# A change to a kernel

A Trainium2 kernel in raw Bass. Each change is traced through the code before it is run; then its result is given, and at the end why.

## The inputs

The reference program's inputs, by name, type and shape:

~~~text
L0_attn_x: float32 [32, 512, 256]
L0_attn_decay_logit: float32 [256]
L0_attn_W: float32 [256, 256]
L0_attn_b: float32 [256]
L0_attn_conv_w: float32 [256, 1, 5]
L0_attn_conv_b: float32 [256]
L0_ffn_Wp1: float32 [256, 128]
L0_ffn_bp1: float32 [128]
L0_ffn_Wp2: float32 [128, 8]
L0_ffn_bp2: float32 [8]
L0_ffn_W1: float32 [8, 256, 512]
L0_ffn_b1: float32 [8, 512]
L0_ffn_W2: float32 [8, 512, 256]
L0_ffn_b2: float32 [8, 256]
L0_ffn_Wo: float32 [256, 256]
L0_ffn_bo: float32 [256]
L0_c: float32 [32, 256]
L0_wmod: float32 [256, 1536]
~~~

## The kernel

This version passes the check below. Lines that stand in the diff are not repeated here, as marked.

~~~python
import concourse.bass as bass
from concourse import mybir
from contextlib import ExitStack
def adaln_attention_ffn_kernel(nc, x, decay_logit, W, b, conv_w, conv_b, Wp1, bp1, Wp2, bp2,
                               W1, b1, W2, b2, Wo, bo, c_in, wmod, out):
    f32 = mybir.dt.float32
    f32r = mybir.dt.float32r
    u32 = mybir.dt.uint32
    ALU = mybir.AluOpType
    ACT = mybir.ActivationFunctionType
    P = 128
    B, T, D = x.shape
    E, _, F = W1.shape
    NAV = Wp1.shape[1]
    TAPS = conv_w.shape[2]
    PAD = (TAPS - 1) // 2
    TT = T // P
    DC = D // P
# ... lines 19 to 30 stand in the diff
    def tok(dram):
        return dram.rearrange("(t p) d -> p t d", p=P)
    with ExitStack() as ctx:
        def sb(name, shape, dt=f32):
            return ctx.enter_context(nc.sbuf_tensor(name, shape, dt))
        def bank(name):
            return ctx.enter_context(nc.psum_tensor(name, [P, 512], f32))
# ... lines 38 to 43 stand in the diff
        fresh = sb("fresh", [P, DC])
        w_nat = sb("w_nat", [P, DC, D])
        mixT = sb("mixT", [P, DC, D])
        taps = sb("taps", [P, DC, TAPS])
        bias_b = sb("bias_b", [P, DC])
        bias_c = sb("bias_c", [P, DC])
        bias_bc = sb("bias_bc", [P, DC])
        wp1 = sb("wp1", [P, DC, NAV])
        bp1_sb = sb("bp1_sb", [P, 1])
        wp2 = sb("wp2", [P, E])
        bp2_sb = sb("bp2_sb", [1, E])
        wo = sb("wo", [P, DC, D])
        b1_all = sb("b1_all", [P, E, FC])
        b2_all = sb("b2_all", [P, DC, E])
        bo_all = sb("bo_all", [E, D])
        c_nat = sb("c_nat", [B, D])
        silu_cT = sb("silu_cT", [P, DC, B])
        wmod_sb = sb("wmod_sb", [P, DC, 6 * D])
        mods = sb("mods", [P, B, MODS])
        gate_raw = sb("gate_raw", [P, DC, B])
        gate_sign = sb("gate_sign", [P, DC, B])
        gate_size = sb("gate_size", [P, DC, B])
        gate = sb("gate", [P, DC, B])
        gb_raw = sb("gb_raw", [B, D])
        gb_sign = sb("gb_sign", [B, D])
        gb_size = sb("gb_size", [B, D])
        gb_rows = sb("gb_rows", [B, D])
# ... lines 71 to 79 stand in the diff
        x_sb = sb("x_sb", [P, 2, TT, D])
        modc = sb("modc", [P, 2, MODS])
        st1 = sb("st1", [P, TT, 6])
        mv1 = sb("mv1", [P, TT, 2])
        ve1 = sb("ve1", [P, TT])
        rstd1 = sb("rstd1", [P, TT])
        mr1 = sb("mr1", [P, TT])
        nmr1 = sb("nmr1", [P, TT])
        xn1 = sb("xn1", [P, TT, D])
        h = sb("h", [P, DC, T + 2 * PAD])
        S = sb("S", [P, DC, T])
        r1T = sb("r1T", [P, DC, T])
        x1 = sb("x1", [P, 2, TT, D])
        st2 = sb("st2", [P, TT, 6])
        mv2 = sb("mv2", [P, TT, 2])
        ve2 = sb("ve2", [P, TT])
        rstd2 = sb("rstd2", [P, TT])
# ... lines 97 to 111 stand in the diff
        TR = [bank("TR0"), bank("TR1")]
        U = [bank("U0"), bank("U1")]
        Q = [bank("Q0"), bank("Q1")]
        s_setup = sem("s_setup")
        s_wmod = sem("s_wmod")
        s_w2 = [sem("s_w2a"), sem("s_w2b")]
        s_pool_const = sem("s_pool_const")
        s_pe_setup = sem("s_pe_setup")
# ... lines 120 to 133 stand in the diff
        stats1_ready = sem("stats1_ready")
        pool_rstd1 = sem("pool_rstd1")
        norm1_ready = sem("norm1_ready")
        xn1_ready = sem("xn1_ready")
        t1_done = sem("t1_done")
        h_ready = sem("h_ready")
        S_ready = sem("S_ready")
        mix_done = sem("mix_done")
        conv_step = sem("conv_step")
        conv_done = sem("conv_done")
        r1_ready = sem("r1_ready")
        t2_done = sem("t2_done")
        x1_ready = sem("x1_ready")
        dve_st2 = sem("dve_st2")
        stats2_ready = sem("stats2_ready")
        pool_rstd2 = sem("pool_rstd2")
        norm2_ready = sem("norm2_ready")
        xn2_ready = sem("xn2_ready")
        t3_done = sem("t3_done")
        hid_ready = sem("hid_ready")
        r_nav = sem("r_nav")
        nav_ready = sem("nav_ready")
        r_logits = sem("r_logits")
# ... lines 157 to 176 stand in the diff
                slot(2 * m + 1, m, 1)
            for i in range(B - 4, B + 1):
                slot(i, i // 2, i % 2)
        def inside(i, off):
            return not isinstance(i, int) or 0 <= i + off < B
        block = ctx.enter_context(nc.Block())
        @block.sync
        def _(sp):
            def load_x(i, half, par):
                wait(sp, x1_ready, 2 * (i - 1))
                sp.dma_start(x_sb[:, par], tok(x[bass.ds(i, 1)].rearrange("o t d -> (o t) d"))).then_inc(x_loaded[par], 16)
            load_x(0, 0, 0)
            load_x(1, 0, 1)
            small = [(decay[:, :], decay_logit.rearrange("(c p) -> p c", p=P)),
                     (w_nat[:, :, :], W.rearrange("(c p) d -> p c d", p=P)),
                     (c_nat[:, :], c_in),
                     (taps[:, :, :], conv_w.rearrange("(c p) o k -> p c (o k)", p=P)),
                     (bias_b[:, :], b.rearrange("(c p) -> p c", p=P)),
                     (bias_c[:, :], conv_b.rearrange("(c p) -> p c", p=P)),
                     (wp1[:, :, :], Wp1.rearrange("(c p) n -> p c n", p=P)),
                     (bp1_sb[:, :], bp1.rearrange("(p o) -> p o", o=1)),
                     (wp2[:, :], Wp2),
                     (bp2_sb[:, :], bp2.rearrange("(o e) -> o e", o=1)),
                     (wo[:, :, :], Wo.rearrange("(c p) d -> p c d", p=P)),
                     (bo_all[:, :], bo.rearrange("(o d) -> o d", o=1).to_broadcast([E, D]))]
            with nc.allow_non_contiguous_dma(reason="small vectors onto partitions"):
                for dst, src in small:
                    sp.dma_start(dst, src).then_inc(s_setup, 16)
                for e in range(E):
                    sp.dma_start(b1_all[:, e, :], b1[e].rearrange("(c p) -> p c", p=P)).then_inc(s_setup, 16)
# ... lines 207 to 226 stand in the diff
                    sp.wait_ge(s_setup, SETUP_LOADED)
# ... lines 228 to 236 stand in the diff
                if inside(i, -1):
                    for k in range(HB):
                        sp.wait_ge(o_ready, HB * (i - 1) + k + 1)
                        ts = slice(k * TPB, (k + 1) * TPB)
                        sp.dma_start(tok(out[bass.ds(i - 1, 1)].rearrange("o t d -> (o t) d"))[:, ts], o_sb[:, 1 - par, ts]).then_inc(stored[1 - par], 16)
                if inside(i, 3) and inside(i, 1):
                    load_x(i + 3, half + 1, 1 - par)
            slots(sp, slot)
            for q in stored:
                sp.wait_ge(q, 16 * HB * B // 2)
        @block.gpsimd
        def _(pool):
            nc.gpsimd.memset(ident[:, :], 0.0).then_inc(s_pool_const, 1)
            nc.gpsimd.memset(eps_t[:, :], EPS).then_inc(s_pool_const, 1)
            nc.gpsimd.memset(minus_half[:, :], -0.5).then_inc(s_pool_const, 1)
            nc.gpsimd.memset(minus_one[:, :], -1.0).then_inc(s_pool_const, 1)
            nc.gpsimd.memset(ones_r[:, :].bitcast(f32), 1.0).then_inc(s_pool_const, 1)
            nc.gpsimd.memset(beta_w[:, :, :].bitcast(f32), 0.0).then_inc(s_pool_const, 1)
            nc.gpsimd.memset(h[:, :, :], 0.0).then_inc(s_pool_const, 1)
            pool.wait_ge(s_pool_const, 7)
            nc.gpsimd.affine_select(out=ident[:, :], in_=ident[:, :], compare_op=ALU.not_equal, fill=1.0,
                                    base=0, pattern=[[-1, P]], channel_multiplier=1).then_inc(s_pool_const, 1)
            def norm_scale(b_, stats_ready, consumed, mv, ve, rstd, mr, nmr, steps, ready):
                pool.wait_ge(stats_ready, b_ + 1)
                wait(pool, consumed, TT * b_)
                nc.gpsimd.tensor_tensor(ve[:, :], mv[:, :, 1], eps_t[:, :], ALU.add).then_inc(steps, 1)
                pool.wait_ge(steps, 3 * b_ + 1)
                nc.gpsimd.tensor_tensor(rstd[:, :], ve[:, :], minus_half[:, :], ALU.pow).then_inc(steps, 1)
                pool.wait_ge(steps, 3 * b_ + 2)
                nc.gpsimd.tensor_tensor(mr[:, :], mv[:, :, 0], rstd[:, :], ALU.mult).then_inc(steps, 1)
# ... lines 267 to 276 stand in the diff
            act.wait_ge(s_setup, SETUP_LOADED)
            nc.scalar.activation(keep[:, :], decay[:, :], ACT.Sigmoid).then_inc(s_act_setup, 1)
            act.wait_ge(s_pe_setup, 1)
            for c in range(DC):
                nc.scalar.activation(silu_cT[:, c], Y[0][:, c * B:(c + 1) * B], ACT.Silu).then_inc(s_act_setup, 1)
            act.wait_ge(s_dve_setup, 1)
            act.wait_ge(s_pe_setup, 2)
# ... lines 284 to 300 stand in the diff
                for j in range(TT):
                    nc.scalar.activation(dst[:, j], src[:, j], ACT.Identity, bias=nmr[:, j:j + 1],
# ... lines 303 to 308 stand in the diff
                if inside(i, 1):
                    wait(act, t2_done, HB * (i + 1))
                    for c in range(DC):
                        act.wait_ge(conv_done, DC * (i + 1) + c + 1)
# ... lines 313 to 342 stand in the diff
            step = [0]
            def done(ins):
                ins.then_inc(s_dve_setup, 1)
                step[0] += 1
                return step[0]
            dve.wait_ge(s_act_setup, 1)
            done(nc.vector.tensor_scalar(fresh[:, :], keep[:, :], -1.0, 1.0, ALU.mult, ALU.add))
            dve.wait_ge(s_setup, SETUP_LOADED)
            n = done(nc.vector.tensor_tensor(bias_bc[:, :], bias_b[:, :], bias_c[:, :], ALU.add))
            dve.wait_ge(s_pe_setup, 3)
            view = TR[0][:, 0:5 * DC * B].rearrange("p (g c r) -> p g c r", g=5, c=DC)
            m4 = mods[:, :, :].rearrange("p r (g c) -> p g c r", c=DC)
            done(nc.vector.tensor_copy(m4[:, SA // DC], view[:, 0]))
            done(nc.vector.tensor_scalar_add(m4[:, CA // DC], view[:, 1], 1.0))
            done(nc.vector.tensor_copy(m4[:, SB // DC], view[:, 3]))
            done(nc.vector.tensor_scalar_add(m4[:, CB // DC], view[:, 4], 1.0))
            n = done(nc.vector.tensor_copy(gate_raw[:, :, :], view[:, 2]))
            dve.wait_ge(s_dve_setup, n)
            done(nc.vector.tensor_scalar(gate_sign[:, :, :], gate_raw[:, :, :], 0.0, 2.0, ALU.is_ge, ALU.mult))
            n = done(nc.vector.scalar_tensor_tensor(out=gate_size[:, :, :], in0=gate_raw[:, :, :], scalar=-1.0, in1=gate_raw[:, :, :], op0=ALU.mult, op1=ALU.max))
            dve.wait_ge(s_dve_setup, n)
            n = done(nc.vector.tensor_scalar_max(gate_size[:, :, :], gate_size[:, :, :], GATE_MIN))
            dve.wait_ge(s_dve_setup, n)
            n = done(nc.vector.scalar_tensor_tensor(out=gate[:, :, :], in0=gate_sign[:, :, :], scalar=-1.0,
                                                    in1=gate_size[:, :, :], op0=ALU.add, op1=ALU.mult))
            dve.wait_ge(s_pe_setup, 4)
            n = done(nc.vector.tensor_copy(gb_raw[:, :], TR[1][0:B, 0:D]))
            dve.wait_ge(s_dve_setup, n)
            done(nc.vector.tensor_scalar(gb_sign[:, :], gb_raw[:, :], 0.0, 2.0, ALU.is_ge, ALU.mult))
            n = done(nc.vector.scalar_tensor_tensor(out=gb_size[:, :], in0=gb_raw[:, :], scalar=-1.0, in1=gb_raw[:, :], op0=ALU.mult, op1=ALU.max))
            dve.wait_ge(s_dve_setup, n)
            n = done(nc.vector.tensor_scalar_max(gb_size[:, :], gb_size[:, :], GATE_MIN))
            dve.wait_ge(s_dve_setup, n)
            n = done(nc.vector.scalar_tensor_tensor(out=gb_rows[:, :], in0=gb_sign[:, :], scalar=-1.0,
                                                    in1=gb_size[:, :], op0=ALU.add, op1=ALU.mult))
            assert n == GATES_DONE
            for c in range(DC):
                done(nc.vector.tensor_copy(mods[:, :, GA + c], gate[:, c, :]))
                n = done(nc.vector.tensor_scalar(mods[:, :, GAB + c], gate[:, c, :], bias_bc[:, c:c + 1], None, ALU.mult))
            dve.wait_ge(s_pe_setup, 5)
            n = done(nc.vector.tensor_tensor(beta[:, :], U[0][0:E, 0:D], bo_all[:, :], ALU.add))
            dve.wait_ge(s_dve_setup, n)
            n = done(nc.vector.tensor_scalar_mul(beta3[:, :], beta[:, :], OUT_SCALE))
            dve.wait_ge(s_dve_setup, n)
            n = done(nc.vector.tensor_copy(beta_parts[:, 0, :], beta3[:, :]))
            dve.wait_ge(s_dve_setup, n)
# ... lines 389 to 399 stand in the diff
                        if k == 0:
                            dve.wait_ge(mix_done, DC * b_ + c + 1)
                        else:
                            dve.wait_ge(conv_step, (TAPS - 1) * DC * b_ + DC * (k - 1) + c + 1)
                        ins = nc.vector.scalar_tensor_tensor(out=Y[c][:, :], in0=h[:, c, k:k + T], scalar=taps[:, c, k:k + 1],
                                                             in1=Y[c][:, :], op0=ALU.mult, op1=ALU.add)
                        ins.then_inc(conv_step if k < TAPS - 1 else conv_done, 1)
            def router(b_, par):
                dve.wait_ge(r_logits, b_ + 1)
                nc.vector.tensor_tensor(logits[:, :], TR[0][0:1, 8:8 + E], bp2_sb[:, :], ALU.add).then_inc(dve_router, 1)
                count = snapped(dve, 2 * b_ + 1)
                dve.wait_ge(s_pool_const, 8)
                dve.wait_ge(dve_router, count)
                nc.vector.max(top8[:, :], logits[:, :]).then_inc(dve_router, 1)
                count = snapped(dve, 2 * b_ + 2)
                dve.wait_ge(s_pool_const, 8)
                dve.wait_ge(dve_router, count)
                nc.vector.max_index(sel8[:, par], top8[:, :], logits[:, :]).then_inc(sel_ready, 1)
            def residual2(b_, half, par):
                for k in range(HB):
                    ts = slice(k * TPB, (k + 1) * TPB)
                    if k == 0:
                        dve.wait_ge(gb_loaded[par], 16 * (half + 1))
                        wait(dve, stored[par], 16 * HB * half)
                    dve.wait_ge(down_done, HB * b_ + k + 1)
                    nc.vector.tensor_tensor(o_sb[:, par, ts], Q[k][:, :].rearrange("p (t d) -> p t d", d=D),
# ... lines 426 to 434 stand in the diff
                used, full = snapped(dve, b_), snapped(dve, TT * (b_ + 1))
                dve.wait_ge(s_pool_const, 8)
                wait(dve, norm1_ready, used)
                dve.wait_ge(dve_st1, full)
                for j in range(TT):
                    ins = nc.vector.bn_aggr(mv1[:, j], st1[:, j])
                ins.then_inc(stats1_ready, 1)
            def residual1(b_, par):
                wait(dve, o_ready, HB * (b_ - 1))
                for k in range(HB):
                    ts = slice(k * TPB, (k + 1) * TPB)
                    dve.wait_ge(t2_done, HB * b_ + k + 1)
                    nc.vector.tensor_tensor(x1[:, par, ts], x_sb[:, par, ts], TR[k][:, :].rearrange("p (t d) -> p t d", d=D),
                                            ALU.add).then_inc(x1_ready, 1)
                for j in range(TT):
                    dve.wait_ge(x1_ready, HB * b_ + j // TPB + 1)
                    nc.vector.bn_stats(st2[:, j], x1[:, par, j]).then_inc(dve_st2, 1)
                used, full = snapped(dve, b_), snapped(dve, TT * (b_ + 1))
                dve.wait_ge(s_pool_const, 8)
                wait(dve, norm2_ready, used)
                dve.wait_ge(dve_st2, full)
                for j in range(TT):
                    ins = nc.vector.bn_aggr(mv2[:, j], st2[:, j])
                ins.then_inc(stats2_ready, 1)
            def scan(b_):
                wait(dve, mix_done, DC * b_)
                for c in range(DC):
                    dve.wait_ge(h_ready, DC * b_ + c + 1)
                    nc.vector.tensor_tensor_scan(S[:, c], keep[:, c:c + 1].to_broadcast([P, T]), h[:, c, PAD:PAD + T],
# ... lines 464 to 481 stand in the diff
            mm = nc.tensor.matmul
            pe.wait_ge(s_pool_const, 8)
            pe.wait_ge(s_setup, SETUP_LOADED)
            for c in range(DC):
                ins = nc.tensor.transpose(Y[0][:, c * B:(c + 1) * B], c_nat[:, c * P:(c + 1) * P], ident[0:B, 0:B])
            ins.then_inc(s_pe_setup, 1)
            for d in range(DC):
                for e in range(DC):
                    ins = nc.tensor.transpose(Y[1][:, d * D + e * P:d * D + (e + 1) * P], w_nat[:, e, d * P:(d + 1) * P], ident[:, :])
            ins.then_inc(s_pe_setup, 1)
            pe.wait_ge(s_act_setup, 1 + DC)
            pe.wait_ge(s_wmod, 16)
            for g in range(5):
                for d in range(DC):
                    col = (g * DC + d) * B
                    for c in range(DC):
                        ins = mm(TR[0][:, col:col + B], wmod_sb[:, c, g * D + d * P:g * D + (d + 1) * P], silu_cT[:, c],
                                 start=(c == 0), stop=(c == DC - 1))
            ins.then_inc(s_pe_setup, 1)
            for c in range(DC):
                ins = mm(TR[1][0:B, 0:D], silu_cT[:, c], wmod_sb[:, c, 5 * D:6 * D], start=(c == 0), stop=(c == DC - 1))
            ins.then_inc(s_pe_setup, 1)
            for c in range(DC):
# ... lines 505 to 528 stand in the diff
                    tj = slice(j * P, (j + 1) * P)
# ... lines 530 to 561 stand in the diff
                    for k in range(HB):
                        for t in range(TPB):
                            j = k * TPB + t
                            for c in range(DC):
                                ins = nc.tensor.transpose(TR[k][:, t * D + c * P:t * D + (c + 1) * P],
                                                          r1T[:, c, j * P:(j + 1) * P], ident[:, :])
                        ins.then_inc(t2_done, 1)
                if inside(i, 2):
# ... lines 570 to 589 stand in the diff
_INS = ['L0_attn_x', 'L0_attn_decay_logit', 'L0_attn_W', 'L0_attn_b', 'L0_attn_conv_w', 'L0_attn_conv_b',
        'L0_ffn_Wp1', 'L0_ffn_bp1', 'L0_ffn_Wp2', 'L0_ffn_bp2', 'L0_ffn_W1', 'L0_ffn_b1', 'L0_ffn_W2', 'L0_ffn_b2',
        'L0_ffn_Wo', 'L0_ffn_bo', 'L0_c', 'L0_wmod']
_OUTS = [((32, 512, 256), 'float32')]
def kernel(**inputs):
    import numpy as _np
    import concourse.bacc as _bacc
    from concourse import mybir as _mybir
    from concourse.bass_utils import run_bass_kernel_spmd as _run
    nc = _bacc.Bacc("TRN2", target_bir_lowering=False, num_devices=1)
    arrays, args = {}, []
    for name in _INS:
        a = _np.ascontiguousarray(inputs[name])
        arrays[f"in_{name}_dram"] = a
        args.append(nc.dram_tensor(f"in_{name}_dram", a.shape, _mybir.dt.from_np(a.dtype), kind="ExternalInput").ap())
    for i, (shape, dtype) in enumerate(_OUTS):
        dt = _mybir.dt.from_np(_np.dtype(dtype))
        args.append(nc.dram_tensor(f"out_{i}_dram", shape, dt, kind="ExternalOutput").ap())
    adaln_attention_ffn_kernel(nc, *args)
    r = _run(nc, [arrays], core_ids=[0])
    got = tuple(r.results[0][f"out_{i}_dram"] for i in range(len(_OUTS)))
    return got[0]
~~~

## The check

Each version is built for the chip and then run in the instruction-level simulator with its race detector on. The run must end, and the outputs must be finite and agree with the reference within bounds. A version can fail by a data race, a semaphore race, a deadlock, NaN or inf, wrong values, a read of memory that it has not written, or a refusal by the build. The simulator fills memory that was never written with NaN and refuses most reads of bytes that still belong to an earlier tile. The race detector takes semaphore waits and drains, with what follows from them, as order. Queue order serves between TensorE's matmuls and transposes, except in the row-tile case below; on another engine it does not order a compute instruction's write after an earlier compute instruction's read, whatever the distance. It also counts as data races, when nothing orders them, two engines on one PSUM bank and 32-partition quadrant, reads included; two matmuls from different row tiles of one tiling mode into one bank and quadrant; and two Pool instructions in which different Q7 cores both read or both write the same 16 partitions, the cores being counted from each operand's start partition. A wait on an engine's compute instruction covers its earlier compute instructions. Most reads of SBUF or PSUM bytes last written under another tensor's name are refused, padding included.

## Change 1, to the kernel above

~~~diff
--- before.py
+++ after.py
@@ -19,12 +19,16 @@
     FC = F // P
     TPB = 512 // D
     HB = TT // TPB
+    GP = 2
     EPS = 1e-5
     OUT_SCALE = 0.3
     GATE_MIN = 0.25
     CA, SA, GA, GAB, CB, SB = (DC * n for n in range(6))
     MODS = 6 * DC
-    PACK = FC * D + FC
+    UP = DC * F
+    DOWN = FC * D
+    PACK = 2 * DOWN + FC
+    up_table = nc.dram_tensor("up_table", (E, P, 2 * UP), f32, kind="Internal").ap()
     down_table = nc.dram_tensor("down_table", (E, P, PACK), f32, kind="Internal").ap()
     beta_table = nc.dram_tensor("beta_table", (E, 2, D), f32, kind="Internal").ap()
     gate_table = nc.dram_tensor("gate_table", (B, D), f32, kind="Internal").ap()
@@ -38,6 +42,7 @@
         def sem(name):
             return ctx.enter_context(nc.semaphore(name))
         ident = sb("ident", [P, P])
+        ident_r = sb("ident_r", [P, P], f32r)
         ones_r = sb("ones_r", [P, P], f32r)
         decay = sb("decay", [P, DC])
         keep = sb("keep", [P, DC])
@@ -71,9 +76,9 @@
         beta = sb("beta", [E, D])
         beta3 = sb("beta3", [E, D])
         beta_parts = sb("beta_parts", [E, 2, D], f32r)
+        w1_nat = sb("w1_nat", [P, 2, UP])
         w2_nat = sb("w2_nat", [P, 2, FC, D])
-        w2T = sb("w2T", [P, 2, DC, F])
-        pack = sb("pack", [P, 2, PACK])
+        w2T = sb("w2T", [P, DC, F])
         eps_t = sb("eps_t", [P, TT])
         minus_half = sb("minus_half", [P, TT])
         minus_one = sb("minus_one", [P, TT])
@@ -97,15 +102,19 @@
         mr2 = sb("mr2", [P, TT])
         nmr2 = sb("nmr2", [P, TT])
         xn2 = sb("xn2", [P, TT, D])
-        hid = sb("hid", [P, 2, DC, T])
+        hid = sb("hid", [P, DC, T])
+        hid_hi = sb("hid_hi", [P, 2, DC, T], f32r)
+        hid_lo = sb("hid_lo", [P, 2, DC, T], f32r)
         nav = sb("nav", [P, 1])
         logits = sb("logits", [1, E])
         top8 = sb("top8", [1, 8])
         sel8 = sb("sel8", [1, 2, 8], u32)
-        up_w = sb("up_w", [P, 2, DC, F])
-        down_w = sb("down_w", [P, 2, PACK])
+        up_w = sb("up_w", [P, 2, 2 * UP], f32r)
+        down_w = sb("down_w", [P, 2, PACK], f32r)
         beta_w = sb("beta_w", [P, 2, D], f32r)
-        hg = sb("hg", [P, FC, T])
+        g = sb("g", [P, FC, T])
+        g_hi = sb("g_hi", [P, FC, T], f32r)
+        g_lo = sb("g_lo", [P, FC, T], f32r)
         gb_bc = sb("gb_bc", [P, 2, D])
         o_sb = sb("o_sb", [P, 2, TT, D])
         Y = [bank("Y0"), bank("Y1")]
@@ -120,14 +129,20 @@
         s_act_setup = sem("s_act_setup")
         s_dve_setup = sem("s_dve_setup")
         s_tables = sem("s_tables")
+        s_w1 = [sem("s_w1a"), sem("s_w1b")]
+        s_ident_r = sem("s_ident_r")
         s_w2T_mm = sem("s_w2T_mm")
         s_w2T_cp = sem("s_w2T_cp")
         s_comb = sem("s_comb")
-        s_pack = sem("s_pack")
-        s_packed_out = [sem("s_packed_a"), sem("s_packed_b")]
+        s_up_hi = sem("s_up_hi")
+        s_up_lo = sem("s_up_lo")
+        s_down_hi = sem("s_down_hi")
+        s_down_lo = sem("s_down_lo")
+        s_saved = [sem("s_saved0"), sem("s_saved1")]
         x_loaded = [sem("x_loaded0"), sem("x_loaded1")]
         gb_loaded = [sem("gb_loaded0"), sem("gb_loaded1")]
-        w_loaded = [sem("w_loaded0"), sem("w_loaded1")]
+        up_loaded = [sem("up_loaded0"), sem("up_loaded1")]
+        down_loaded = [sem("down_loaded0"), sem("down_loaded1")]
         stored = [sem("stored0"), sem("stored1")]
         modc_ready = sem("modc_ready")
         dve_st1 = sem("dve_st1")
@@ -157,20 +172,29 @@
         dve_router = sem("dve_router")
         sel_ready = sem("sel_ready")
         up_done = sem("up_done")
-        gelu_ready = sem("gelu_ready")
+        gelu_out = sem("gelu_out")
+        g_hi_ready = sem("g_hi_ready")
+        g_lo_ready = sem("g_lo_ready")
+        g_lo_dve = sem("g_lo_dve")
+        hid_hi_ready = sem("hid_hi_ready")
+        hid_lo_ready = sem("hid_lo_ready")
         down_done = sem("down_done")
         scaled = sem("scaled")
         o_ready = sem("o_ready")
         SETUP_LOADED = 16 * (12 + E + DC)
         GATES_DONE = 16
         SETUP_STEPS = GATES_DONE + 2 * DC + 4
+        EXPERTS_AT = {(-3, "start"): (0, 1, 2), (-2, "middle"): (3,), (-2, "end"): (4,),
+                      (-1, "start"): (5,), (-1, "middle"): (6,), (-1, "end"): (7,)}
+        def experts_at(i, place):
+            return EXPERTS_AT.get((i, place), ()) if isinstance(i, int) else ()
         def wait(eng, s, v):
             if not isinstance(v, int) or v > 0:
                 eng.wait_ge(s, v)
         def snapped(eng, v):
             return v if isinstance(v, int) else eng.snap(eng.to_reg(v), min_val=0, max_val=4096)
         def slots(eng, slot):
-            for i in range(-2, 4):
+            for i in range(-3, 4):
                 slot(i, i // 2, i % 2)
             with eng.Fori(2, B // 2 - 2) as m:
                 slot(2 * m, m, 0)
@@ -207,20 +231,27 @@
                 for c in range(DC):
                     sp.dma_start(b2_all[:, c, :], b2[:, c * P:(c + 1) * P].rearrange("e p -> p e")).then_inc(s_setup, 16)
             sp.dma_start(wmod_sb[:, :, :], wmod.rearrange("(c p) n -> p c n", p=P)).then_inc(s_wmod, 16)
-            for e in range(E):
-                wait(sp, s_w2T_mm, e - 1)
-                sp.dma_start(w2_nat[:, e % 2], W2[e].rearrange("(c p) d -> p c d", p=P)).then_inc(s_w2[e % 2], 16)
+            for e in range(E + 1):
+                if e < E:
+                    wait(sp, s_w2T_mm, e - 1)
+                    sp.dma_start(w2_nat[:, e % 2], W2[e].rearrange("(c p) d -> p c d", p=P)).then_inc(s_w2[e % 2], 16)
+                    wait(sp, s_up_lo, e - 1)
+                    sp.dma_start(w1_nat[:, e % 2].rearrange("p (c f) -> p c f", c=DC),
+                                 W1[e].rearrange("(c p) f -> p c f", p=P)).then_inc(s_w1[e % 2], 16)
                 if e >= 1:
-                    wait(sp, s_pack, e * 2)
-                    sp.dma_start(down_table[e - 1], pack[:, (e - 1) % 2]).then_inc(s_packed_out[(e - 1) % 2], 16)
-            wait(sp, s_pack, E * 2)
-            sp.dma_start(down_table[E - 1], pack[:, (E - 1) % 2]).then_inc(s_packed_out[(E - 1) % 2], 16)
+                    q = (e - 1) % 2
+                    sp.wait_ge(s_up_lo, e)
+                    sp.dma_start(up_table[e - 1], up_w[:, q].bitcast(f32)).then_inc(s_saved[q], 16)
+                    sp.wait_ge(s_down_lo, 2 * e)
+                    sp.dma_start(down_table[e - 1, :, 0:2 * DOWN], down_w[:, q, 0:2 * DOWN].bitcast(f32)).then_inc(s_saved[q], 16)
+            with nc.allow_non_contiguous_dma(reason="up biases behind the down weights"):
+                sp.dma_start(down_table[:, :, 2 * DOWN:PACK].rearrange("e p f -> p e f"), b1_all[:, :, :]).then_inc(s_tables, 16)
             sp.wait_ge(s_dve_setup, SETUP_STEPS)
             sp.dma_start(gate_table, gb_rows[:, :]).then_inc(s_tables, 16)
             sp.dma_start(beta_table, beta_parts[:, :, :].bitcast(f32)).then_inc(s_tables, 16)
-            sp.wait_ge(s_tables, 32)
-            for q in s_packed_out:
-                sp.wait_ge(q, 16 * E // 2)
+            sp.wait_ge(s_tables, 48)
+            for q in s_saved:
+                sp.wait_ge(q, 16 * E)
             def slot(i, half, par):
                 if inside(i, 0):
                     used, chosen = snapped(sp, HB * (i - 1)), snapped(sp, i + 1)
@@ -228,9 +259,9 @@
                     wait(sp, down_done, used)
                     sp.wait_ge(sel_ready, chosen)
                     e = sp.value_load(sel8[0:1, par, 0:1], min_val=0, max_val=E - 1)
-                    sp.dma_start(up_w[:, par], W1[bass.ds(e, 1)].rearrange("o (c p) f -> p (o c) f", p=P)).then_inc(w_loaded[par], 16)
-                    sp.dma_start(down_w[:, par], down_table[bass.ds(e, 1)].rearrange("o p n -> p (o n)")).then_inc(w_loaded[par], 16)
-                    sp.dma_start(beta_w[0:2, par].bitcast(f32), beta_table[bass.ds(e, 1)].rearrange("o k d -> (o k) d")).then_inc(w_loaded[par], 16)
+                    sp.dma_start(up_w[:, par].bitcast(f32), up_table[bass.ds(e, 1)].rearrange("o p n -> p (o n)")).then_inc(up_loaded[par], 16)
+                    sp.dma_start(down_w[:, par].bitcast(f32), down_table[bass.ds(e, 1)].rearrange("o p n -> p (o n)")).then_inc(down_loaded[par], 16)
+                    sp.dma_start(beta_w[0:2, par].bitcast(f32), beta_table[bass.ds(e, 1)].rearrange("o k d -> (o k) d")).then_inc(down_loaded[par], 16)
                 if inside(i, 1):
                     wait(sp, scaled, HB * i)
                     sp.dma_start(gb_bc[:, 1 - par], gate_table[bass.ds(i + 1, 1)].to_broadcast([P, D])).then_inc(gb_loaded[1 - par], 16)
@@ -267,10 +298,27 @@
                 pool.wait_ge(steps, 3 * b_ + 3)
                 nc.gpsimd.tensor_tensor(nmr[:, :], mr[:, :], minus_one[:, :], ALU.mult).then_inc(ready, 1)
             def slot(i, half, par):
-                if inside(i, 2):
-                    norm_scale(i + 2, stats1_ready, xn1_ready, mv1, ve1, rstd1, mr1, nmr1, pool_rstd1, norm1_ready)
+                opp = 1 - par
+                if inside(i, 0):
+                    wait(pool, down_done, HB * (i - 1))
+                    for c in range(DC):
+                        pool.wait_ge(hid_hi_ready, DC * i + c + 1)
+                        nc.gpsimd.tensor_tensor(hid_lo[:, par, c], hid[:, c], hid_hi[:, par, c].bitcast(f32),
+                                                ALU.subtract).then_inc(hid_lo_ready, 1)
+                def g_low(f):
+                    pool.wait_ge(g_hi_ready, FC * i + f + 1)
+                    nc.gpsimd.tensor_tensor(g_lo[:, f], g[:, f], g_hi[:, f].bitcast(f32), ALU.subtract).then_inc(g_lo_ready, 1)
+                if inside(i, 0):
+                    wait(pool, down_done, HB * i)
+                    for f in range(GP // 2):
+                        g_low(f)
                 if inside(i, 1):
                     norm_scale(i + 1, stats2_ready, xn2_ready, mv2, ve2, rstd2, mr2, nmr2, pool_rstd2, norm2_ready)
+                if inside(i, 0):
+                    for f in range(GP // 2, GP):
+                        g_low(f)
+                if inside(i, 3):
+                    norm_scale(i + 3, stats1_ready, xn1_ready, mv1, ve1, rstd1, mr1, nmr1, pool_rstd1, norm1_ready)
             slots(pool, slot)
         @block.scalar
         def _(act):
@@ -284,17 +332,14 @@
             for c in range(DC):
                 nc.scalar.activation(mixT[:, c], Y[1][:, c * D:(c + 1) * D], ACT.Copy,
                                      scale=fresh[:, c:c + 1]).then_inc(s_act_setup, 1)
-            for e in range(E):
+            def expert(e):
+                act.wait_ge(s_w1[e % 2], 16 * (e // 2 + 1))
+                wait(act, s_saved[e % 2], 32 * (e // 2))
+                nc.scalar.copy(up_w[:, e % 2, 0:UP], w1_nat[:, e % 2]).then_inc(s_up_hi, 1)
                 for k in range(2):
                     act.wait_ge(s_comb, 2 * e + k + 1)
-                    if e >= 2 and k == 0:
-                        act.wait_ge(s_packed_out[e % 2], 16 * (e // 2))
-                    n = FC // 2 * D
-                    ins = nc.scalar.activation(pack[:, e % 2, k * n:(k + 1) * n], Q[k][:, :], ACT.Copy, scale=OUT_SCALE)
-                    if k == 0:
-                        ins.then_inc(s_pack, 1)
-                    else:
-                        nc.scalar.copy(pack[:, e % 2, FC * D:], b1_all[:, e, :]).then_inc(s_pack, 1)
+                    nc.scalar.activation(down_w[:, e % 2, k * DOWN // 2:(k + 1) * DOWN // 2], Q[k][:, :], ACT.Copy,
+                                         scale=OUT_SCALE).then_inc(s_down_hi, 1)
             def normalise(b_, src, dst, rstd, nmr, scale_ready, used, ready):
                 act.wait_ge(scale_ready, b_ + 1)
                 wait(act, used, DC * b_)
@@ -303,6 +348,8 @@
                                          scale=rstd[:, j:j + 1]).then_inc(ready, 1)
             def slot(i, half, par):
                 opp = 1 - par
+                for e in experts_at(i, "start"):
+                    expert(e)
                 if inside(i, 0):
                     act.wait_ge(r_nav, i + 1)
                     nc.scalar.activation(nav[:, :], TR[0][:, 0:1], ACT.Gelu, bias=bp1_sb[:, 0:1]).then_inc(nav_ready, 1)
@@ -313,30 +360,44 @@
                         nc.scalar.activation(r1T[:, c], Y[c][:, :], ACT.Identity, bias=modc[:, opp, GAB + c:GAB + c + 1],
                                              scale=modc[:, opp, GA + c:GA + c + 1]).then_inc(r1_ready, 1)
                 if inside(i, 2):
-                    normalise(i + 2, x_sb[:, par], xn1, rstd1, nmr1, norm1_ready, t1_done, xn1_ready)
                     wait(act, conv_done, DC * (i + 2))
                     act.wait_ge(modc_ready, i + 3)
                     for c in range(DC):
                         act.wait_ge(t1_done, DC * (i + 2) + c + 1)
                         nc.scalar.activation(h[:, c, PAD:PAD + T], Y[c][:, :], ACT.Identity, bias=modc[:, par, SA + c:SA + c + 1],
                                              scale=modc[:, par, CA + c:CA + c + 1]).then_inc(h_ready, 1)
+                for e in experts_at(i, "middle"):
+                    expert(e)
                 def gelus(f0, f1):
                     for f in range(f0, f1):
                         act.wait_ge(up_done, FC * i + f + 1)
-                        nc.scalar.activation(hg[:, f], U[f % 2][:, :], ACT.Gelu,
-                                             bias=down_w[:, par, FC * D + f:FC * D + f + 1]).then_inc(gelu_ready, 1)
-                if inside(i, 0):
+                        nc.scalar.activation(g[:, f], U[f % 2][:, :], ACT.Gelu,
+                                             bias=down_w[:, par, 2 * DOWN + f:2 * DOWN + f + 1].bitcast(f32)).then_inc(gelu_out, 1)
+                        act.wait_ge(gelu_out, FC * i + f + 1)
+                        nc.scalar.copy(g_hi[:, f], g[:, f]).then_inc(g_hi_ready, 1)
+                if inside(i, 0):
+                    act.wait_ge(down_loaded[par], 32 * (half + 1))
                     wait(act, down_done, HB * i)
                     gelus(0, FC // 2)
                 if inside(i, 1):
                     normalise(i + 1, x1[:, opp], xn2, rstd2, nmr2, norm2_ready, t3_done, xn2_ready)
                 if inside(i, 0):
                     gelus(FC // 2, FC)
-                if inside(i, 1):
+                if inside(i, 3):
+                    normalise(i + 3, x_sb[:, opp], xn1, rstd1, nmr1, norm1_ready, t1_done, xn1_ready)
+                for e in experts_at(i, "end"):
+                    expert(e)
+                if inside(i, 1):
+                    wait(act, hid_lo_ready, DC * (i + 1))
+                    wait(act, r_nav, i + 1)
+                    wait(act, down_done, HB * i)
                     for c in range(DC):
                         act.wait_ge(t3_done, DC * (i + 1) + c + 1)
-                        nc.scalar.activation(hid[:, opp, c], TR[c][:, :], ACT.Identity, bias=modc[:, opp, SB + c:SB + c + 1],
+                        nc.scalar.activation(hid[:, c], TR[c][:, :], ACT.Identity, bias=modc[:, opp, SB + c:SB + c + 1],
                                              scale=modc[:, opp, CB + c:CB + c + 1]).then_inc(hid_ready, 1)
+                    for c in range(DC):
+                        act.wait_ge(hid_ready, DC * (i + 1) + c + 1)
+                        nc.scalar.copy(hid_hi[:, opp, c], hid[:, c]).then_inc(hid_hi_ready, 1)
             slots(act, slot)
         @block.vector
         def _(dve):
@@ -389,11 +450,23 @@
             n = done(nc.vector.tensor_tensor(beta_parts[:, 1, :], beta3[:, :], beta_parts[:, 0, :].bitcast(f32), ALU.subtract))
             dve.wait_ge(s_dve_setup, n)
             assert n == SETUP_STEPS
-            for e in range(E):
+            nc.vector.tensor_copy(ident_r[:, :], ident[:, :]).then_inc(s_ident_r, 1)
+            def down_low(e):
+                for k in range(2):
+                    cols = slice(k * DOWN // 2, (k + 1) * DOWN // 2)
+                    dve.wait_ge(s_down_hi, 2 * e + k + 1)
+                    nc.vector.scalar_tensor_tensor(out=down_w[:, e % 2, DOWN + cols.start:DOWN + cols.stop], in0=Q[k][:, :],
+                                                   scalar=OUT_SCALE, in1=down_w[:, e % 2, cols].bitcast(f32),
+                                                   op0=ALU.mult, op1=ALU.subtract).then_inc(s_down_lo, 1)
+            def expert(e):
                 dve.wait_ge(s_w2T_mm, e + 1)
-                wait(dve, s_comb, 2 * (e - 1))
+                wait(dve, s_comb, 2 * e)
                 for c in range(DC):
-                    nc.vector.tensor_copy(w2T[:, e % 2, c], Y[c][:, :]).then_inc(s_w2T_cp, 1)
+                    nc.vector.tensor_copy(w2T[:, c], U[c][:, :]).then_inc(s_w2T_cp, 1)
+                dve.wait_ge(s_up_hi, e + 1)
+                nc.vector.tensor_tensor(up_w[:, e % 2, UP:2 * UP], w1_nat[:, e % 2], up_w[:, e % 2, 0:UP].bitcast(f32),
+                                        ALU.subtract).then_inc(s_up_lo, 1)
+                down_low(e)
             def conv(b_):
                 for k in range(TAPS):
                     for c in range(DC):
@@ -426,9 +499,10 @@
                                             gb_bc[:, par:par + 1].to_broadcast([P, TPB, D]), ALU.mult).then_inc(scaled, 1)
                     dve.wait_ge(scaled, HB * b_ + k + 1)
                     nc.vector.tensor_tensor(o_sb[:, par, ts], o_sb[:, par, ts], x1[:, par, ts], ALU.add).then_inc(o_ready, 1)
-            def stats1(b_, half, par):
+            def modulation(b_, par):
                 wait(dve, hid_ready, DC * (b_ - 1))
                 nc.vector.tensor_copy(modc[:, par:par + 1, :], mods[:, bass.ds(b_, 1), :]).then_inc(modc_ready, 1)
+            def stats1(b_, half, par):
                 dve.wait_ge(x_loaded[par], 16 * (half + 1))
                 for j in range(TT):
                     nc.vector.bn_stats(st1[:, j], x_sb[:, par, j]).then_inc(dve_st1, 1)
@@ -464,18 +538,31 @@
                                                  0.0, ALU.mult, ALU.add).then_inc(S_ready, 1)
             def slot(i, half, par):
                 opp = 1 - par
+                for e in experts_at(i, "start"):
+                    expert(e)
                 if inside(i, 1):
                     conv(i + 1)
                 if inside(i, 0):
                     router(i, par)
                 if inside(i, 2):
-                    stats1(i + 2, half + 1, par)
+                    modulation(i + 2, par)
                 if inside(i, -1):
                     residual2(i - 1, half - 1 if par == 0 else half, opp)
                 if inside(i, 1):
                     residual1(i + 1, opp)
+                for e in experts_at(i, "middle"):
+                    expert(e)
                 if inside(i, 2):
                     scan(i + 2)
+                if inside(i, 3):
+                    stats1(i + 3, half + 2 if par else half + 1, opp)
+                if inside(i, 0):
+                    wait(dve, down_done, HB * i)
+                    for f in range(GP, FC):
+                        dve.wait_ge(g_hi_ready, FC * i + f + 1)
+                        nc.vector.tensor_tensor(g_lo[:, f], g[:, f], g_hi[:, f].bitcast(f32), ALU.subtract).then_inc(g_lo_dve, 1)
+                for e in experts_at(i, "end"):
+                    expert(e)
             slots(dve, slot)
         @block.tensor
         def _(pe):
@@ -505,24 +592,28 @@
                 ins = mm(U[0][0:E, 0:D], b2_all[:, c], wo[:, c], start=(c == 0), stop=(c == DC - 1))
             ins.then_inc(s_pe_setup, 1)
             pe.wait_ge(s_act_setup, 1 + 2 * DC)
-            for e in range(E):
+            pe.wait_ge(s_dve_setup, SETUP_STEPS)
+            pe.wait_ge(s_ident_r, 1)
+            def expert(e):
                 pe.wait_ge(s_w2[e % 2], 16 * (e // 2 + 1))
                 wait(pe, s_w2T_cp, DC * e)
                 for c in range(DC):
                     for f in range(FC):
-                        ins = nc.tensor.transpose(Y[c][:, f * P:(f + 1) * P], w2_nat[:, e % 2, f, c * P:(c + 1) * P], ident[:, :])
+                        ins = nc.tensor.transpose(U[c][:, f * P:(f + 1) * P], w2_nat[:, e % 2, f, c * P:(c + 1) * P], ident[:, :])
                 ins.then_inc(s_w2T_mm, 1)
                 pe.wait_ge(s_w2T_cp, DC * (e + 1))
-                wait(pe, s_pack, 2 * e)
+                wait(pe, s_down_lo, 2 * e)
                 for k in range(2):
                     for f in range(FC // 2):
                         fk = k * FC // 2 + f
                         for c in range(DC):
-                            ins = mm(Q[k][:, f * D:(f + 1) * D], w2T[:, e % 2, c, fk * P:(fk + 1) * P], wo[:, c],
+                            ins = mm(Q[k][:, f * D:(f + 1) * D], w2T[:, c, fk * P:(fk + 1) * P], wo[:, c],
                                      start=(c == 0), stop=(c == DC - 1))
                     ins.then_inc(s_comb, 1)
-            pe.wait_ge(s_pack, 2 * E)
-            pe.wait_ge(s_dve_setup, SETUP_STEPS)
+            def three(out_, w_hi, w_lo, m_hi, m_lo, start, stop):
+                mm(out_, w_lo, m_hi, start=start, stop=False)
+                mm(out_, w_hi, m_lo, start=False, stop=False)
+                return mm(out_, w_hi, m_hi, start=False, stop=stop)
             def down(b_, par, k):
                 for t in range(TPB):
                     j = k * TPB + t
@@ -530,32 +621,32 @@
                     cols = Q[k][:, t * D:(t + 1) * D]
                     mm(cols, ones_r[:, :], beta_w[:, par], start=True, stop=False)
                     for c in range(DC):
-                        mm(Q[k][:, t * D + c * P:t * D + (c + 1) * P], hid[:, par, c, tj], ident[:, :], start=False, stop=False)
+                        for part in (hid_lo, hid_hi):
+                            mm(Q[k][:, t * D + c * P:t * D + (c + 1) * P], part[:, par, c, tj], ident_r[:, :], start=False, stop=False)
                     for f in range(FC):
-                        ins = mm(cols, hg[:, f, tj], down_w[:, par, f * D:(f + 1) * D], start=False, stop=(f == FC - 1))
+                        ins = three(cols, g_hi[:, f, tj], g_lo[:, f, tj], down_w[:, par, f * D:(f + 1) * D],
+                                    down_w[:, par, DOWN + f * D:DOWN + (f + 1) * D], False, f == FC - 1)
                 ins.then_inc(down_done, 1)
             def slot(i, half, par):
                 opp = 1 - par
-                if inside(i, 1):
-                    pe.wait_ge(S_ready, DC * (i + 2))
-                    for e in range(DC):
-                        for d in range(DC):
-                            ins = mm(Y[e][:, :], mixT[:, d, e * P:(e + 1) * P], S[:, d], start=(d == 0), stop=(d == DC - 1))
-                        ins.then_inc(mix_done, 1)
+                for e in experts_at(i, "start"):
+                    expert(e)
+                if inside(i, -1):
+                    pe.wait_ge(down_loaded[opp], 32 * (half if par == 0 else half + 1))
+                    pe.wait_ge(g_lo_ready, GP * i)
+                    pe.wait_ge(g_lo_dve, (FC - GP) * i)
+                    wait(pe, scaled, HB * (i - 1))
+                    down(i - 1, opp, 0)
                 if inside(i, 0):
                     pe.wait_ge(hid_ready, DC * (i + 1))
                     for c in range(DC):
-                        ins = mm(TR[0][:, 0:1], wp1[:, c], hid[:, par, c, T - 1:T], start=(c == 0), stop=(c == DC - 1))
+                        ins = mm(TR[0][:, 0:1], wp1[:, c], hid[:, c, T - 1:T], start=(c == 0), stop=(c == DC - 1))
                     ins.then_inc(r_nav, 1)
                 if inside(i, -1):
-                    pe.wait_ge(gelu_ready, FC * i)
-                    wait(pe, scaled, HB * (i - 2) + HB)
-                    down(i - 1, opp, 0)
+                    down(i - 1, opp, 1)
                 if inside(i, 0):
                     pe.wait_ge(nav_ready, i + 1)
                     mm(TR[0][0:1, 8:8 + E], nav[:, :], wp2[:, :], start=True, stop=True).then_inc(r_logits, 1)
-                if inside(i, -1):
-                    down(i - 1, opp, 1)
                 if inside(i, 1):
                     wait(pe, sel_ready, i + 1)
                     pe.wait_ge(r1_ready, DC * (i + 2))
@@ -570,20 +661,35 @@
                     wait(pe, r1_ready, DC * (i + 2))
                     for c in range(DC):
                         for j in range(TT):
-                            pe.wait_ge(xn1_ready, TT * (i + 2) + j + 1)
+                            if c == 0:
+                                pe.wait_ge(xn1_ready, TT * (i + 2) + j + 1)
                             ins = nc.tensor.transpose(Y[c][:, j * P:(j + 1) * P], xn1[:, j, c * P:(c + 1) * P], ident[:, :])
                         ins.then_inc(t1_done, 1)
-                if inside(i, 0):
-                    pe.wait_ge(w_loaded[par], 48 * (half + 1))
+                for e in experts_at(i, "middle"):
+                    expert(e)
+                if inside(i, 0):
+                    pe.wait_ge(up_loaded[par], 16 * (half + 1))
+                    pe.wait_ge(hid_lo_ready, DC * (i + 1))
                     for f in range(FC):
-                        wait(pe, gelu_ready, FC * i + f - 1)
+                        wait(pe, gelu_out, FC * i + f - 1)
                         for c in range(DC):
-                            ins = mm(U[f % 2][:, :], up_w[:, par, c, f * P:(f + 1) * P], hid[:, par, c], start=(c == 0), stop=(c == DC - 1))
+                            w = c * F + f * P
+                            ins = three(U[f % 2][:, :], up_w[:, par, w:w + P], up_w[:, par, UP + w:UP + w + P],
+                                        hid_hi[:, par, c], hid_lo[:, par, c], c == 0, c == DC - 1)
                         ins.then_inc(up_done, 1)
+                if inside(i, 2):
+                    pe.wait_ge(S_ready, DC * (i + 3))
+                    for e in range(DC):
+                        for d in range(DC):
+                            ins = mm(Y[e][:, :], mixT[:, d, e * P:(e + 1) * P], S[:, d], start=(d == 0), stop=(d == DC - 1))
+                        ins.then_inc(mix_done, 1)
+                for e in experts_at(i, "end"):
+                    expert(e)
                 if inside(i, 1):
                     for c in range(DC):
                         for j in range(TT):
-                            pe.wait_ge(xn2_ready, TT * (i + 1) + j + 1)
+                            if c == 0:
+                                pe.wait_ge(xn2_ready, TT * (i + 1) + j + 1)
                             ins = nc.tensor.transpose(TR[c][:, j * P:(j + 1) * P], xn2[:, j, c * P:(c + 1) * P], ident[:, :])
                         ins.then_inc(t3_done, 1)
             slots(pe, slot)
~~~

### Trace

1. The hunks, in order.
- Constants: GP=2, UP, DOWN, a wider PACK, and a new DRAM `up_table`. Q[k] of 512 columns equals `FC // 2 * D` in the removed code, so with D=256 FC=4, F=512, DC=2, TT=4, HB=2, UP=DOWN=1024, PACK=2052. E=8 and B=32.
- Buffers: `ident_r`, `w1_nat`, `hid_hi/lo`, `g`, `g_hi/lo` are added; `up_w` and `down_w` double as f32r; `pack` and `hg` go; `w2T` and `hid` become single.
- Semaphores: `s_w1`, `s_up_*`, `s_down_*`, `s_saved`, `up_loaded`, `down_loaded`, and gelu, hid and g splits. `EXPERTS_AT` is new, and slots begin at -3.
- SP: one loop loads W1 and W2 and saves the split tables; slot loads come from the tables.
- Pool: hid_lo and g_lo subtractions; norm1 moves to batch i+3.
- ACT, DVE, PE: expert setup moves into slots -3 to -1; stats1 and normalise move to i+3; matmuls become three f32r products; mix moves.

2. Space. Growth in bytes per partition: w1_nat +8192, w2T -4096, pack -8224, hid -4096, hid_hi/lo +16384, up_w +8192, down_w +8192, g set against hg +16384, ident_r +512. That is +41440. Some declarations are left out, so no exact total can be formed; the large printed buffers (wmod_sb 12288, x_sb, x1, o_sb and w2_nat 8192 each, several of 4096) leave the sum well below the roughly 208 KiB the Trainium skill gives as usable.

3. Operand kinds. `three` multiplies f32r by f32r, and `ident_r` is f32r beside `hid_hi/lo`. Each output stays in one bank: U[f % 2] is 512 fp32 and cols is 256. GpSimd's new operands (`hid`, `hid_hi`, `hid_lo`, `g`, `g_hi`, `g_lo`) are all in SBUF, so its ban from PSUM holds. The DVE `down_low` has one PSUM input, Q[k], and one SBUF input, which the Trainium skill's PSUM page permits. No illegal operand appears.

4. Expert buffers. Does ACT overwrite `up_w[e % 2]` while it is being saved? `wait(act, s_saved[e % 2], 32 * (e // 2))`: each expert adds two 16s to s_saved[q], so e=2 waits for 32, both saves of expert 0. The DVE low half follows `dve.wait_ge(s_up_hi, e + 1)`, hence the same saves. `w1_nat` is reloaded after `wait(sp, s_up_lo, e - 1)`, which for e=2 is expert 0's DVE read, itself after ACT's. Closed.

5. PSUM in experts. PE writes U[c], and DVE copies it after `s_w2T_mm, e + 1`. PE writes U again only after `s_w2T_cp, DC * e`. ACT reads Q[k], then DVE reads the same Q[k] after `s_down_hi, 2 * e + k + 1`, so the two readers never meet. PE rewrites Q after `s_down_lo, 2 * e`. Setup's U[0] is read before SETUP_STEPS, on which PE waits. Closed.

6. First slots. At i=-3, par=1 and half=-2. PE, DVE and ACT run experts 0, 1, 2. DVE then runs stats1(0) with `half + 2 if par` = 0, waiting x_loaded[0] >= 16: preloaded by `load_x(0, 0, 0)`. At i=-2 (par 0, half -1) stats1(1) has half 0 and waits x_loaded[1] >= 16: preloaded by `load_x(1, 0, 1)`. The st1 rewrite by stats1(1) follows scan(0), which waits h_ready; that comes through xn1 and Pool's norm from bn_aggr of batch 0. Closed for these two.

7. Slot -1. Here par=1, half=-1, opp=0. `inside(-1, 3)` is 0 <= 2 < 32, so DVE runs `stats1(2, 1, 0)`. Its first line waits `x_loaded[0]` >= 16 * 2 = 32. Who supplies the second 16? Only `load_x` increments x_loaded. The two calls before the setup list give 16 to each parity. The next call is `load_x(i + 3, half + 1, 1 - par)` inside SP's slot; at i=-3 and -2 `inside(i, 1)` is false, so the first is at i=-1: load_x(2, 0, 0).

8. When does SP reach its slot -1? `slots(sp, slot)` follows the whole save loop. At e=8 that loop has `sp.wait_ge(s_up_lo, e)` with 8, then `sp.wait_ge(s_down_lo, 2 * e)` with 16, and later `sp.wait_ge(q, 16 * E)` with 128 per parity. s_up_lo is incremented once per DVE expert, so 8 needs expert 7.

9. Where is expert 7 on DVE? `(-1, "end"): (7,)`. The DVE slot order is start, conv, router, modulation, residuals, middle, scan, `if inside(i, 3): stats1(...)`, g_low, and last `for e in experts_at(i, "end"): expert(e)`. So expert 7 comes after stats1(2) in DVE's stream. stats1(2) waits for batch 2's load; SP issues that load only after expert 7's s_up_lo; DVE issues expert 7 only after stats1(2). That is a cycle.

10. Can another engine break it? s_up_lo is incremented only in DVE's `expert`. A wait on DVE stops what follows on that queue, since the Trainium skill's TensorE page gives VectorE a strict FIFO. ACT is caught too: normalise(2) waits norm1_ready 3, which Pool gives only after stats1_ready 3, and ACT's expert 7 lies behind it. Only PE can begin expert 7. Nothing printed adds another x load: the SP hunk and the lines around it show every call between setup and slots.

11. Is the point reached? Experts 0 to 6 need W1 and W2 loads up to e=6, whose waits (s_w2T_mm and s_up_lo 5; saves up to expert 4) are met by experts before 7. At e=7 the saves need expert 6, placed at (-1, "middle") before stats1(2). conv(0) needs mix(0), done by PE at slot -2. residual1(0) needs t2 at slot -1, and scan(1) needs h(1), from norm1(1) at slot -2. So DVE arrives at stats1(2) with x_loaded[0] at 16.

12. Remaining places, briefly. The steady state would be sound: for i >= 0, load_x(i+3) waits x1_ready 2(i+2), given by residual1(i+1) before stats1(i+3) in the same DVE slot. modulation(i+2) waits hid_ready for batch i, so modc is free. Bias columns of `down_w` come from `down_table` under `down_loaded`, before the gelus. No race shows before slot -1.

13. Weighing. The cycle between DVE's stats1(2), SP's wait for s_up_lo 8 and DVE's expert 7 is independent of timing and is met before any output is stored. No earlier refusal or race was found. The forecast is a deadlock in slot -1, with x_loaded[0] stuck at 16 and s_up_lo at 7.

Verdict before the run: it deadlocks (chance of passing: 3 in 100).

### Result

The version deadlocked.

~~~text
DeadlockException: Deadlock detected!
simulate(): machine quiescent with 9 timeline(s) still parked — deadlock:
  Core 0: SP waits for DVE, DVE waits for SP.
  The program has branches, so an instruction said to be still to come may never run.
  Core 0: SP is stuck at I-134 (DMACopy, kernel.py:244): s_up_lo (Sem116) is 7 and must be >= 8. DVE I-1799 (TensorTensor, kernel.py:467) would add 1, but comes 12 instructions after I-1783, where DVE is stuck.
  Core 0: DVE is stuck at I-1783 (BNStats, kernel.py:508): x_loaded0 (Sem121) is 16 and must be >= 32. SP I-146 (DMACopy, kernel.py:211) would add 16, but comes 7 instructions after I-134, where SP is stuck; 3 more instructions would add to it.
  Core 0: PE is stuck at I-2925 (EventSemaphore, just before kernel.py:610): s_w2T_cp (Sem113) is 14 and must be >= 16. DVE I-1796 (TensorCopy, kernel.py:465) would add 1, but comes 10 instructions after I-1783, where DVE is stuck; 1 more instruction would add to it.
  Core 0: PL is stuck at I-604 (EventSemaphore, just before kernel.py:293): stats1_ready (Sem133) is 2 and must be >= 3. DVE I-1793 (BNStatsAggregate, kernel.py:514) would add 1, but comes 8 instructions after I-1783, where DVE is stuck; 7 more instructions would add to it.
  Core 0: ACT is stuck at I-1028 (EventSemaphore, just before kernel.py:347): norm1_ready (Sem135) is 2 and must be >= 3.
~~~

## Trying a fix

Steps 7 to 9 found this cycle: DVE at I-1783 in stats1(2) has x_loaded0 at 16 of 32, SP at I-134 has s_up_lo at 7 of 8. Batch 2's load must precede SP's expert 7 save waits; moving expert 7 would also mean reordering ACT.

~~~diff
--- before.py
+++ after.py
@@ -233,4 +233,6 @@
             sp.dma_start(wmod_sb[:, :, :], wmod.rearrange("(c p) n -> p c n", p=P)).then_inc(s_wmod, 16)
             for e in range(E + 1):
+                if e == E:
+                    load_x(2, 1, 0)
                 if e < E:
                     wait(sp, s_w2T_mm, e - 1)
@@ -271,5 +273,5 @@
                         ts = slice(k * TPB, (k + 1) * TPB)
                         sp.dma_start(tok(out[bass.ds(i - 1, 1)].rearrange("o t d -> (o t) d"))[:, ts], o_sb[:, 1 - par, ts]).then_inc(stored[1 - par], 16)
-                if inside(i, 3) and inside(i, 1):
+                if inside(i, 3) and inside(i, 0):
                     load_x(i + 3, half + 1, 1 - par)
             slots(sp, slot)
~~~

The load's own wait is for x1_ready 2, which residual1(0) gives before DVE's expert 6; the e=7 save waits ahead of it on SP need expert 6, which comes before stats1(2), and expert 7's weights are already requested. So stats1(2) gets x_loaded[0] at 32, and ACT and DVE reach expert 7. The changed guard keeps slot -1 from loading batch 2 twice; slot 0 still loads batch 3. No space is added. The risk is a race or wrong value in slots that the deadlock hid. Chance of passing: 85 in 100.

The patched version passed the check.

The run confirms that the deadlock is gone and that the check finds no fault behind it; the patched version was not run on a chip. The patch cures the fault and gives up no part of the change. Its wait adds no order in practice, since `sp.wait_ge(s_up_lo, e)` at e=7 already stands after residual1(0). Expert 7 could instead go before stats1(2) on DVE and before `normalise` of batch 2 on ACT, which was not tried.

## Why change 1 failed

The case is decided by the code's wait graph: a cycle among in-order queues whose waits cannot be met at any timing. Before the change no SP wait ahead of the slots depended on work inside a slot, and `stats1(i + 2, ...)` met batch 2 in slot 0, after SP's slot -1 could load it. A chip would hang too: the Trainium skill's page on hangs lists unsatisfiable semaphore waits (not run).

The trace in hindsight. Steps 7 to 9 decided it, and they hold. The message confirms step 10, with PE alone inside expert 7 and ACT and Pool held downstream, and step 11's arrival with experts 0 to 6 done. Step 2 is wrong to say that some declarations are left out: the kernel and the diff together print every buffer. Its growth of 41440 bytes is right, and the build having reached simulation settles the space doubt. The passing run of the patched version also bears out steps 4, 5 and 12 for the checker, since it keeps the buffers and waits that they judge.

To carry over. When setup work is moved into pipeline slots, or a consumer is moved earlier, check that the load the consumer waits for is not issued behind a wait on work that can run only after that consumer, whether on its own queue or through another queue's waits.
